# A change to a kernel

A Trainium2 kernel in raw Bass. Each change is traced through the code before it is run; then its result is given, and at the end why.

## The inputs

From the reference program:

~~~python
kernel_name = 'mk_macaron_d1_jaxref_r8_3406a5'
~~~

The reference program's inputs, by name, type and shape:

~~~text
L0_attn_x: float32 [4, 512, 128]
L0_attn_Wq: float32 [128, 1024]
L0_attn_Wk: float32 [128, 1024]
L0_attn_Wv: float32 [128, 1024]
L0_attn_Wo: float32 [1024, 128]
L0_ffn_router_w: float32 [128, 8]
L0_ffn_w1: float32 [8, 128, 128]
L0_ffn_w2: float32 [8, 128, 128]
L0_ffn_shared_gate_up: float32 [128, 256]
L0_ffn_shared_down: float32 [128, 128]
L0_ffn_shared_gate_w: float32 [128, 1]
~~~

## The kernel

This version passes the check below. Parts that the changes do not touch are left out, as marked.

~~~python
import concourse.bass as bass
from concourse import mybir
from contextlib import ExitStack
def macaron_kernel(nc, x_in, wq_in, wk_in, wv_in, wo_in, router_in, w1_in, w2_in, gate_up_in,
                   down_in, shared_gate_in, out):
    fp32 = mybir.dt.float32
    fp32r = mybir.dt.float32r
    int32 = mybir.dt.int32
    ALU = mybir.AluOpType
    ACT = mybir.ActivationFunctionType
    AX = mybir.AxisListType
    ds = bass.ds
    B, S, D = x_in.shape
    E, _, F = w1_in.shape
    HD = 64
    H = wq_in.shape[1] // HD
    BLK = 64
    P = 128
    QT = S // P
    NBLK = S // BLK
    PAIRS = H // 2
    UNITS = B * H
    NE = E + 1
    NH = NE + 1
    EPS = 1e-5
    RSQRT_SEED = float(0x5F3759DF)
    FAR = -3.0e38
    TINY = 2.0 ** -60
    TILES = B * QT
    CR = HD + 2 * NBLK
    ctx = ExitStack()
    with ctx:
        def sb(name, shape, dt=fp32):
            return ctx.enter_context(nc.sbuf_tensor(name, shape, dt))
        def sem(name):
            return ctx.enter_context(nc.semaphore(name))
# ... lines 37 to 39 left out
        w1_hi = sb("w1_hi", [D, NH * F], fp32r)
        w1_lo = sb("w1_lo", [D, NH * F], fp32r)
        w2 = sb("w2", [F, NE * D])
        router_hi = sb("router_hi", [D, P], fp32r)
        router_lo = sb("router_lo", [D, P], fp32r)
        wqkv = sb("wqkv", [D, 3, H * HD])
        wo = sb("wo", [2 * HD, PAIRS * D])
        oT = sb("oT", [2 * HD, B * PAIRS * S])
        w_raw = oT[:, 0:NH * F]
        router_raw = oT[:, 2048:2048 + P]
        sel_raw = oT[:, 4096:4096 + NE * P]
        block_raw = oT[HD:CR, 8192:8192 + S]
        xs_hi = sb("xs_hi", [D, S], fp32r)
        xs_lo = sb("xs_lo", [D, S], fp32r)
# ... lines 54 to 56 left out
        NU = 4
# ... lines 58 to 63 left out
        half = sb("half", [P, 2, 2 * NBLK, BLK // 2])
        pT = sb("pT", [P, QT, S])
        hid = e_sb[:, :, :].rearrange("p g (n s) -> p (g n) s", n=2)
        hc = pT
        logitT = pT[0:NE, :, :].rearrange("e b s -> e (b s)")
        xn = half[:, :, :, :].rearrange("p a b c -> p a (b c)")
        comb = xn[:, 0, :].rearrange("p (t e) -> p t e", e=32)
        rt = qk_pair[:, :, :].rearrange("p a (b c) -> p (a b) c", c=TILES * 16)
        ident = sb("ident", [P, P])
        sel = sb("sel", [P, NE * P], fp32r)
        combT = sb("combT", [P, B * S], fp32r)
        stats = sb("stats", [P, TILES, 6])
        rs = sb("rs", [P, 4, TILES])
        ones8 = sb("ones8", [P, TILES * E])
        reset0 = sb("reset0", [P, TILES * NBLK])
        reset1 = sb("reset1", [P, QT * NBLK])
        far0 = sb("far0", [P, QT * NBLK])
# ... lines 81 to 84 left out
        ctile = sb("ctile", [P, QT, CR])
        psA = ctx.enter_context(nc.psum_tensor("psA", [P, 4, S], fp32))
        psB = [ctx.enter_context(nc.psum_tensor(f"psB{n}", [P, S], fp32)) for n in range(2)]
        psY = ctx.enter_context(nc.psum_tensor("psY", [P, S], fp32))
        psM = ctx.enter_context(nc.psum_tensor("psM", [P, S], fp32))
        cb_banks = (psB[0], psB[1], psM)
        x_in_s = [sem(f"x_in_s{b}") for b in range(B)]; w_in_s = sem("w_in_s"); wa_in_s = sem("wa_in_s")
        r_zero_s = sem("r_zero_s"); r_in_s = sem("r_in_s")
        consts_s = sem("consts_s"); pool_step = sem("pool_step"); split_s = sem("split_s")
        dve_step = sem("dve_step")
        xn_s = sem("xn_s"); xT_ps = sem("xT_ps"); xT_hi_s = sem("xT_hi_s"); xT_lo_s = sem("xT_lo_s")
        logit_ps = sem("logit_ps"); logitT_s = sem("logitT_s"); lt_ps = sem("lt_ps")
        rexp_in = sem("rexp_in"); rexp_s = sem("rexp_s")
        comb_s = sem("comb_s"); combT_ps = sem("combT_ps"); combT_s = sem("combT_s")
        hid_ps = sem("hid_ps"); silu_s = sem("silu_s"); up_s = sem("up_s")
        cb_ps = sem("cb_ps"); hc_s = sem("hc_s"); y_ps = sem("y_ps"); x_s = sem("x_s")
        xs_s = sem("xs_s"); wqk_s = sem("wqk_s"); wv_s = sem("wv_s")
        q_ps = sem("q_ps"); q_hi_s = sem("q_hi_s"); q_lo_s = sem("q_lo_s")
        k_ps = sem("k_ps"); k_hi_s = sem("k_hi_s"); k_lo_s = sem("k_lo_s")
        v_ps = sem("v_ps"); v_s = sem("v_s"); qk0_s = sem("qk0_s"); qk1_s = sem("qk1_s")
# ... lines 105 to 111 left out
        QK_DMAS = 6
        FFN_LAG = 2
        def raw(ap):
            return ap.bitcast(fp32)
        def past(eng, semaphore, count):
            if not isinstance(count, int) or count > 0:
                eng.wait_ge(semaphore, count)
        TURNS = UNITS // NU
        def in_slots(eng, slot):
            for i in (-1, 0):
                for s in range(NU):
                    slot(i, s)
            with eng.Fori(1, TURNS - 1) as i:
                for s in range(NU):
                    slot(i, s)
            for s in range(NU):
                slot(TURNS - 1, s)
        def unit(i, k):
            return i * NU + k
        def pair(i, k):
            return i * (NU // 2) + k // 2
        def is_unit(u):
            return not isinstance(u, int) or 0 <= u < UNITS
        def is_pair(p):
            return not isinstance(p, int) or 0 <= p < UNITS // 2
        @block.sync
        def _(sp):
# ... lines 139 to 142 left out
            for n, w in enumerate((wq_in, wk_in, wv_in)):
                sp.dma_start(wqkv[:, n, :], w).then_inc(wa_in_s, 16)
            sp.dma_start(wo[:, :].rearrange("r (h d) -> r h d", d=D),
                         wo_in.rearrange("(h r) d -> r h d", r=2 * HD)).then_inc(wa_in_s, 16)
            def head_copies(n, h, p, done):
                rows = slice(h * HD, (h + 1) * HD)
                for to in range(2):
                    sp.dma_start(raw(q_hh[n][to * HD:(to + 1) * HD, :]), qk_pair[rows, 0, :])\
                      .then_inc(done, 16)
                sp.dma_start(raw(q_lc[n][0:HD, :]), qk_pair[rows, 1, :]).then_inc(done, 16)
                sp.dma_start(raw(k_hl[n][0:HD, :]), qk_pair[rows, 2, :]).then_inc(done, 16)
                sp.dma_start(raw(k_hb[n][0:HD, :]), qk_pair[rows, 2, :]).then_inc(done, 16)
                sp.dma_start(raw(k_hl[n][HD:2 * HD, :]), qk_pair[rows, 3, :]).then_inc(done, 16)
            def load_xs(b):
                sp.wait_ge(xT_hi_s, B + 1 + b)
                sp.wait_ge(xT_lo_s, B + 1 + b)
                sp.dma_start(raw(xs_hi[:, :]), raw(xT_hi[:, ds(b * S, S)])).then_inc(xs_s, 16)
                sp.dma_start(raw(xs_lo[:, :]), raw(xT_lo[:, ds(b * S, S)])).then_inc(xs_s, 16)
            def slot(i, s):
                u, p = unit(i, s), pair(i, s + NU)
                if is_pair(p):
                    if s % 2 == 0:
                        sp.wait_ge(k_lo_s, p + 1)
                    else:
                        past(sp, sT_ps, QT * (u + 1))
                    head_copies(s, s % 2, p, (qk0_s, qk1_s)[s % 2])
                if s == 2 and is_pair(pair(i, s + 2)) and not (isinstance(i, int) and i < 0):
                    sp.wait_ge(v_ps, pair(i, s + 2))
                    load_xs(unit(i, s + 2) // H)
            load_xs(0)
            in_slots(sp, slot)
            for b in range(B):
                sp.wait_ge(x_s, B + b + 1)
                sp.dma_start(out[b].rearrange("(t p) d -> p t d", p=P),
                             xv[:, b * QT:(b + 1) * QT, :]).then_inc(out_s, 16)
            sp.wait_ge(out_s, 16 * B)
        @block.gpsimd
        def _(pool):
            steps = [0]
            def step(ins):
                steps[0] += 1
                ins.then_inc(pool_step, 1)
                pool.wait_ge(pool_step, steps[0])
            pool.memset(router_raw, 0.0).then_inc(r_zero_s, 1)
            pool.wait_ge(r_zero_s, 1)
            for tile, value in ((ident[:, :], 0.0), (sel_raw, 0.0), (reset0[:, :], 1.0),
                                (reset1[:, :], 1.0), (ones8[:, :], 1.0), (far0[:, :], 0.0),
                                (raw(combT[:, :]), 0.0), (ctile[:, :, :], 0.0), (block_raw, 0.0)):
                step(pool.memset(tile, value))
            step(pool.affine_select(out=ident[:, :], in_=ident[:, :], compare_op=ALU.not_equal, fill=1.0,
                                    base=0, pattern=[[-1, P]], channel_multiplier=1))
            selv = sel_raw[0:2 * NE, :].rearrange("r (e f) -> r e f", f=P)
            for twin in range(2):
                step(pool.affine_select(out=selv, in_=selv, compare_op=ALU.not_equal, fill=1.0,
                                        base=twin * NE, pattern=[[1, NE], [0, P]],
                                        channel_multiplier=-1))
            blv = block_raw.rearrange("r (j k) -> r j k", k=BLK)
            for twin in range(2):
                step(pool.affine_select(out=blv, in_=blv, compare_op=ALU.not_equal, fill=1.0,
                                        base=twin * NBLK, pattern=[[1, NBLK], [0, BLK]],
                                        channel_multiplier=-1))
            for tile, at, value in ((reset0, 0, 0.0), (reset1, NBLK - 1, 0.0), (far0, 0, FAR)):
                tv = tile[:, :].rearrange("p (t j) -> p t j", j=NBLK)
                step(pool.memset(tv[:, :, at:at + 1], value))
            pool.tensor_copy(sel[:, :], sel_raw).then_inc(consts_s, 1)
            pool.wait_ge(consts_s, 1)
            for n in range(NU):
                pool.tensor_copy(k_hb[n][HD:CR, :], block_raw).then_inc(consts_s, 1)
                pool.wait_ge(consts_s, n + 2)
            def split_hi(p, which, used, done):
                past(pool, used, p)
                src = wqkv[:, which, ds((p % PAIRS) * P, P)]
                pool.tensor_copy(w_hi[:, which, :], src).then_inc(done, 1)
                pool.wait_ge(done, 2 * p + 1)
                return src
            def split_lo(src, which, done):
                pool.tensor_tensor(w_lo[:, which, :], src, raw(w_hi[:, which, :]), ALU.subtract)\
                    .then_inc(done, 1)
            QK, VV = slice(0, 2), slice(2, 3)
            def slot(i, s):
                n = unit(i, s + 2)
                if s % 2 == 1:
                    which, used, done, p = QK, k_ps, wqk_s, pair(i, s + 5)
                else:
                    which, used, done, p = VV, v_ps, wv_s, pair(i, s + 2)
                if is_pair(p):
                    src = split_hi(p, which, used, done)
                for g in range(2):
                    if is_unit(n):
                        pool.wait_ge(e_s, 2 * n + g + 1)
                        past(pool, bsum_s, 2 * n + g - 1)
                        ev = e_sb[:, g, :].rearrange("p (j k) -> p j k", k=BLK)
                        pool.tensor_tensor(half[:, g, :, :], ev[:, :, 0:BLK // 2],
                                           ev[:, :, BLK // 2:BLK], ALU.add).then_inc(half_s, 1)
                    if g == 0 and is_pair(p):
                        split_lo(src, which, done)
            pool.wait_ge(wa_in_s, 16 * 4)
            src = split_hi(0, QK, k_ps, wqk_s)
            split_lo(src, QK, wqk_s)
            in_slots(pool, slot)
        @block.scalar
        def _(act):
            act.wait_ge(r_zero_s, 1)
            act.dma_start(router_raw[:, 0:E], router_in).then_inc(r_in_s, 16)
            act.dma_start(router_raw[:, E:NE], shared_gate_in).then_inc(r_in_s, 16)
            act.dma_start(w_raw[:, 0:E * F].rearrange("d (e f) -> d e f", f=F),
                          w1_in.rearrange("e d f -> d e f")).then_inc(w_in_s, 16)
            act.dma_start(w_raw[:, E * F:NH * F], gate_up_in).then_inc(w_in_s, 16)
            act.dma_start(w2[:, 0:E * D].rearrange("f (e d) -> f e d", d=D),
                          w2_in.rearrange("e f d -> f e d")).then_inc(w_in_s, 16)
            act.dma_start(w2[:, E * D:NE * D], down_in).then_inc(w_in_s, 16)
            def turned(norm):
                for b in range(B):
                    act.wait_ge(xT_ps, B * norm + b + 1)
                    nc.scalar.activation(xT_hi[:, b * S:(b + 1) * S], psA[:, b, :], ACT.Copy)\
                        .then_inc(xT_hi_s, 1)
            def ffn(phase):
                turned(2 * phase)
                for b in range(B):
                    act.wait_ge(logit_ps, B * phase + b + 1)
                    nc.scalar.activation(logitT[:, b * S:(b + 1) * S], psB[b % 2][0:NE, :], ACT.Copy)\
                        .then_inc(logitT_s, 1)
                act.wait_ge(rexp_in, phase + 1)
                lv = rt[:, 1, :].rearrange("p (t e) -> p t e", e=16)
                nc.scalar.activation(lv[:, :, 0:E], lv[:, :, 0:E], ACT.Exp).then_inc(rexp_s, 1)
                nc.scalar.activation(lv[:, :, E:NE], lv[:, :, E:NE], ACT.Tanh, scale=0.5)\
                    .then_inc(rexp_s, 1)
                def silu(b, e):
                    g = b + B * phase
                    act.wait_ge(hid_ps, NH * g + e + 1)
                    past(act, hc_s, NE * g + e - 2)
                    nc.scalar.activation(hid[:, e % 3, :], psA[:, e % 4, :], ACT.Silu)\
                        .then_inc(silu_s, 1)
                def experts(b, first):
                    for e in range(NE):
                        silu(b, e)
                        if first and e == 0:
                            for k in range(B):
                                act.wait_ge(combT_ps, B * phase + k + 1)
                                nc.scalar.activation(combT[0:2 * NE, k * S:(k + 1) * S],
                                                     (psM, psY)[k % 2][0:2 * NE, :], ACT.Copy)\
                                    .then_inc(combT_s, 1)
                experts(0, True)
                with act.Fori(1, B) as b:
                    experts(b, False)
            act.wait_ge(w_in_s, 16 * 4)
            act.wait_ge(r_in_s, 32)
            nc.scalar.activation(router_hi[:, :], router_raw, ACT.Copy).then_inc(split_s, 1)
            nc.scalar.activation(w1_hi[:, :], w_raw, ACT.Copy).then_inc(split_s, 1)
            ffn(0)
            turned(1)
# ... lines 294 to 299 left out
            def slot(i, s):
                u, m, n = unit(i, s), unit(i, s + 1), unit(i, s + 2)
                def exps(g):
                    if is_unit(n):
                        act.wait_ge(nm_s, 2 * n + g + 1)
                        past(act, half_s, 2 * n + g - 1)
                        for q in (2 * g, 2 * g + 1):
                            ins = nc.scalar.activation(e_sb[:, g, (q % 2) * S:(q % 2 + 1) * S],
                                                       psA[:, q, :], ACT.Exp,
                                                       bias=nm[:, s % 2, q:q + 1])
                        ins.then_inc(e_s, 1)
                def weighted(k):
                    if is_unit(u):
                        act.wait_ge(sT_ps, QT * u + k + 1)
                        nc.scalar.activation(pT[:, k, :], psB[k % 2][:, :], ACT.Exp).then_inc(pT_s, 1)
                weighted(0)
                weighted(1)
                if is_unit(unit(i, s - 1)):
                    output(unit(i, s - 1), s - 1)
                p, pv = pair(i, s + 4), pair(i, s + 1)
                qk = s % 2 == 0 and is_pair(p)
                if qk:
                    act.wait_ge(q_ps, p + 1)
                    past(act, qk0_s, 16 * QK_DMAS * p)
                    past(act, qk1_s, 16 * QK_DMAS * p)
                    nc.scalar.activation(qk_pair[:, 0, :].bitcast(fp32r), psM[:, :], ACT.Copy,
                                         scale=HD ** -0.5).then_inc(q_hi_s, 1)
                if s % 2 == 1 and is_pair(pv):
                    act.wait_ge(v_ps, pv + 1)
                    nc.scalar.activation(v_st[(s // 2 + 1) % 2][:, :, :].rearrange("p t d -> p (t d)"),
                                         psM[:, :], ACT.Copy).then_inc(v_s, 1)
                exps(0)
                if is_unit(m):
                    act.wait_ge(ln_in, m + 1)
                    nc.scalar.activation(st[:, 2, :], st[:, 2, :], ACT.Ln).then_inc(ln_s, 1)
                weighted(2)
                weighted(3)
                exps(1)
                if is_unit(m):
                    act.wait_ge(cT_ps, m + 1)
                    nc.scalar.activation(q_lc[(s + 1) % NU][HD:CR, :], psA[HD:CR, 0, :], ACT.Copy)\
                        .then_inc(cT_s, 1)
                if qk:
                    act.wait_ge(k_ps, p + 1)
                    nc.scalar.activation(qk_pair[:, 2, :].bitcast(fp32r), psM[:, :], ACT.Copy)\
                        .then_inc(k_hi_s, 1)
            in_slots(act, slot)
            output(UNITS - 1, UNITS - 1)
            for b in range(B):
                act.wait_ge(zT_ps, b + 1)
                nc.scalar.activation(pT[:, b, :], psA[:, b, :], ACT.Copy).then_inc(zT_s, 1)
            ffn(1)
        @block.vector
        def _(dve):
            V = nc.vector
            base, at, turn = [0], [0], [None, 0]
            def post(ins):
                at[0] += 1
                ins.then_inc(dve_step, 1)
                return at[0]
            def need(mark):
                dve.wait_ge(dve_step, base[0] + mark if turn[0] is None
                            else turn[0] * turn[1] + (base[0] + mark))
            def step(ins):
                need(post(ins))
            def norm(phase, ready):
                for b in range(B):
                    ready(b)
                    for t in range(QT * b, QT * (b + 1)):
                        ins = V.bn_stats(stats[:, t, :], x[:, t * D:(t + 1) * D])
                step(ins)
                me, qe, mo, qo = (stats[:, :, k] for k in (1, 2, 4, 5))
                mean, var, y, a = (rs[:, k, :] for k in range(4))
                V.tensor_tensor(a, me, mo, ALU.subtract)
                V.tensor_tensor(mean, me, mo, ALU.add)
                step(V.tensor_tensor(var, qe, qo, ALU.add))
                V.scalar_tensor_tensor(a, a, 0.25, a, ALU.mult, ALU.mult)
                V.tensor_scalar(mean, mean, 0.5, None, ALU.mult)
                step(V.tensor_scalar(var, var, 1.0 / D, EPS, ALU.mult, ALU.add))
                step(V.tensor_tensor(var, var, a, ALU.add))
                step(V.tensor_scalar(y.bitcast(int32), var.bitcast(int32), -0.5, RSQRT_SEED,
                                     ALU.mult, ALU.add))
                for _ in range(3):
                    step(V.scalar_tensor_tensor(a, y, -0.5, var, ALU.mult, ALU.mult))
                    step(V.tensor_tensor(a, a, y, ALU.mult))
                    step(V.scalar_tensor_tensor(y, a, 1.5, y, ALU.add, ALU.mult))
                def lo(b):
                    dve.wait_ge(xT_hi_s, B * phase + b + 1)
                    V.tensor_tensor(xT_lo[:, b * S:(b + 1) * S], psA[:, b, :],
                                    raw(xT_hi[:, b * S:(b + 1) * S]), ALU.subtract)\
                     .then_inc(xT_lo_s, 1)
                for b in range(B):
                    if b >= 2:
                        dve.wait_ge(xT_ps, B * phase + b - 1)
                    for t in range(QT):
                        k = QT * b + t
                        ins = V.tensor_scalar(xn[:, b % 2, t * D:(t + 1) * D], x[:, k * D:(k + 1) * D],
                                              mean[:, k:k + 1], y[:, k:k + 1], ALU.subtract, ALU.mult)
                    ins.then_inc(xn_s, 1)
                    if b >= 1:
                        lo(b - 1)
                lo(B - 1)
            def router(phase):
                logit, ls, m, pc, sel1, sel2, w = (rt[:, n, :].rearrange("p (t e) -> p t e", e=16)
                                                   for n in range(7))
                flat = rt[:, 7, :]
                mask_f, count_f = flat[:, 0:TILES * E], flat[:, TILES * E:2 * TILES * E]
                mask = mask_f.rearrange("p (t e) -> p t e", e=E)
                count = count_f.rearrange("p (t e) -> p t e", e=E)
                def over_e(v):
                    return v.broadcast_to([P, TILES, E])
                dve.wait_ge(lt_ps, phase + 1)
                step(V.tensor_copy(logit[:, :, 0:NE],
                                   psM[:, 0:TILES * 16].rearrange("p (t e) -> p t e", e=16)[:, :, 0:NE]))
                step(V.tensor_reduce(m[:, :, 8:9], logit[:, :, 0:E], AX.X, ALU.max))
                V.tensor_copy(ls[:, :, E:NE], logit[:, :, E:NE])
                V.tensor_tensor(ls[:, :, 0:E], logit[:, :, 0:E], over_e(m[:, :, 8:9]), ALU.subtract)\
                 .then_inc(rexp_in, 1)
                step(V.tensor_tensor(w[:, :, 0:E], logit[:, :, 0:E], over_e(m[:, :, 8:9]), ALU.subtract))
                def first_of(dst):
                    step(V.tensor_tensor_scan(count_f, reset0[:, 0:TILES * E], mask_f, 0.0,
                                              ALU.mult, ALU.add))
                    step(V.scalar_tensor_tensor(dst[:, :, 0:E], count, 1.0, mask,
                                                ALU.is_equal, ALU.mult))
                step(V.tensor_scalar(mask, w[:, :, 0:E], 0.0, None, ALU.is_equal))
                first_of(sel1)
                step(V.scalar_tensor_tensor(w[:, :, 0:E], sel1[:, :, 0:E], FAR, w[:, :, 0:E],
                                            ALU.mult, ALU.add))
                step(V.tensor_reduce(m[:, :, 8:9], w[:, :, 0:E], AX.X, ALU.max))
                step(V.tensor_tensor(mask, w[:, :, 0:E], over_e(m[:, :, 8:9]), ALU.is_equal))
                first_of(sel2)
                step(V.tensor_tensor(sel1[:, :, 0:E], sel1[:, :, 0:E], sel2[:, :, 0:E], ALU.add))
                dve.wait_ge(rexp_s, 2 * phase + 2)
                step(V.tensor_reduce(m[:, :, 9:10], ls[:, :, 0:E], AX.X, ALU.add))
                step(V.reciprocal(m[:, :, 10:11], m[:, :, 9:10]))
                step(V.scalar_tensor_tensor(w[:, :, 0:E], ls[:, :, 0:E], 0.5, sel1[:, :, 0:E],
                                            ALU.mult, ALU.mult))
                V.tensor_tensor(w[:, :, 0:E], w[:, :, 0:E], over_e(m[:, :, 10:11]), ALU.mult)
                step(V.tensor_scalar(w[:, :, E:NE], ls[:, :, E:NE], 0.25, 0.25, ALU.mult, ALU.add))
                step(V.tensor_copy(comb[:, :, 0:NE].bitcast(fp32r), w[:, :, 0:NE]))
                V.tensor_tensor(comb[:, :, NE:2 * NE], w[:, :, 0:NE], comb[:, :, 0:NE],
                                ALU.subtract).then_inc(comb_s, 1)
            def ffn(phase, ready):
                def weigh(b, e):
                    g = b + B * phase
                    dve.wait_ge(silu_s, NE * g + e + 1)
                    src = hid[:, e % 3, :]
                    if e == NE - 1:
                        dve.wait_ge(hid_ps, NH * g + NH)
                        past(dve, hc_s, NE * g)
                        V.tensor_tensor(hid[:, 3, :], src, psA[:, (e + 1) % 4, :], ALU.mult)\
                         .then_inc(up_s, 1)
                        dve.wait_ge(up_s, g + 1)
                        src = hid[:, 3, :]
                    dve.wait_ge(cb_ps, NE * g + e + 1)
                    past(dve, y_ps, NE * g + e - 2)
                    V.tensor_tensor(hc[:, e % 3, :], src, cb_banks[e % 3][:, :], ALU.mult).then_inc(hc_s, 1)
                def add(b):
                    g = b + B * phase
                    dve.wait_ge(y_ps, NE * (g + 1))
                    xb = x[:, ds(b * (QT * D), QT * D)]
                    V.tensor_tensor(xb, xb, psY[:, :], ALU.add).then_inc(x_s, 1)
                norm(2 * phase, ready)
                router(phase)
                for e in range(NE):
                    weigh(0, e)
                with dve.Fori(1, B) as b:
                    for e in range(NE):
                        weigh(b, e)
                        if e == FFN_LAG - 1:
                            add(b - 1)
                add(B - 1)
            step(V.memset(rt[:, :, :], 0.0))
            dve.wait_ge(split_s, 2)
            V.tensor_tensor(router_lo[:, :], router_raw, raw(router_hi[:, :]), ALU.subtract)
            V.tensor_tensor(w1_lo[:, :], w_raw, raw(w1_hi[:, :]), ALU.subtract).then_inc(split_s, 1)
            ffn(0, lambda b: dve.wait_ge(x_in_s[b], 16))
            norm(1, lambda b: dve.wait_ge(x_s, b + 1))
            def tiles(ap):
                return ap.rearrange("p (t j) -> p t j", j=NBLK)
            def each(ap):
                return ap.rearrange("p (t o) -> p t o", o=1).broadcast_to([P, QT, NBLK])
            def slot(i, s):
                m, n = unit(i, s + 1), unit(i, s + 2)
                p = pair(i, s + 4)
                qk = s % 2 == 0 and is_pair(p)
                pm, dd, lsum, back, c = (st[:, k, :] for k in range(5))
                bmax_m, nm_m = bmax[:, (s + 1) % 2, :], nm[:, (s + 1) % 2, :]
                bmax_n, nm_n = bmax[:, s % 2, :], nm[:, s % 2, :]
                def sums(g):
                    dve.wait_ge(half_s, 2 * m + g + 1)
                    V.tensor_reduce(bsum[:, g * 2 * NBLK:(g + 1) * 2 * NBLK], half[:, g, :, :],
                                    AX.X, ALU.add).then_inc(bsum_s, 1)
                def maxima(g):
                    dve.wait_ge(s_ps, 2 * n + g + 1)
                    return post(V.tensor_reduce(
                        bmax_n[:, g * 2 * NBLK:(g + 1) * 2 * NBLK],
                        psA[:, 2 * g:2 * g + 2, :].rearrange("p t (j k) -> p (t j) k", k=BLK),
                        AX.X, ALU.max))
                def negated(g, mark):
                    need(mark)
                    V.tensor_reduce(nm_n[:, 2 * g:2 * g + 2], tiles(bmax_n)[:, 2 * g:2 * g + 2, :],
                                    AX.X, ALU.max, negate=True).then_inc(nm_s, 1)
                if is_unit(m):
                    sums(0)
                    m1 = post(V.tensor_tensor_scan(pm, far0[:, :], bmax_m, FAR, ALU.add, ALU.max))
                if is_unit(n):
                    m3 = maxima(0)
                if is_unit(m):
                    need(m1)
                    m2 = post(V.tensor_tensor(tiles(dd), tiles(pm), each(nm_m), ALU.add))
                if is_unit(n):
                    negated(0, m3)
                if is_unit(m):
                    sums(1)
                    dve.wait_ge(bsum_s, 2 * m + 2)
                    step(V.tensor_tensor_scan(lsum, reset0[:, 0:QT * NBLK], bsum[:, :], 0.0,
                                              ALU.mult, ALU.add))
                    V.tensor_scalar(lsum, lsum, TINY, None, ALU.max).then_inc(ln_in, 1)
                if qk:
                    dve.wait_ge(q_hi_s, p + 1)
                    V.scalar_tensor_tensor(qk_pair[:, 1, :].bitcast(fp32r), psM[:, :], HD ** -0.5,
                                           qk_pair[:, 0, :], ALU.mult, ALU.subtract)\
                     .then_inc(q_lo_s, 1)
                if is_unit(m):
                    dve.wait_ge(ln_s, m + 1)
                    need(m2)
                    step(V.tensor_tensor(lsum, lsum, dd, ALU.subtract))
                    step(V.tensor_tensor_scan(back[:, ::-1], reset1[:, ::-1], lsum[:, ::-1], 0.0,
                                              ALU.mult, ALU.add))
                    step(V.tensor_tensor(tiles(c), each(nm_m), tiles(back), ALU.subtract))
                    step(V.tensor_copy(ctile[:, :, HD:HD + NBLK].bitcast(fp32r), tiles(c)))
                    V.tensor_tensor(ctile[:, :, HD + NBLK:CR], tiles(c), ctile[:, :, HD:HD + NBLK],
                                    ALU.subtract).then_inc(c_s, 1)
                if is_unit(n):
                    m4 = maxima(1)
                    negated(1, m4)
                if qk:
                    dve.wait_ge(k_hi_s, p + 1)
                    V.tensor_tensor(qk_pair[:, 3, :].bitcast(fp32r), psM[:, :], qk_pair[:, 2, :],
                                    ALU.subtract).then_inc(k_lo_s, 1)
            SLOT_MARKS = 9
# ... lines 542 to 556 left out
            for b in range(B):
                dve.wait_ge(z_ps, b + 1)
                xb = x[:, b * (QT * D):(b + 1) * (QT * D)]
                V.tensor_tensor(xb, xb, psB[b % 2][:, :], ALU.add).then_inc(z_s, 1)
            ffn(1, lambda b: dve.wait_ge(z_s, b + 1))
        @block.tensor
        def _(pe):
            T = nc.tensor
            def three(o, w_hi_, w_lo_, r_hi, r_lo):
                T.matmul(o, w_hi_, r_hi, start=True, stop=False)
                T.matmul(o, w_hi_, r_lo, start=False, stop=False)
                return T.matmul(o, w_lo_, r_hi, start=False, stop=True)
            def turn_x(norm):
                for b in range(B):
                    pe.wait_ge(xn_s, B * norm + b + 1)
                    for t in range(QT):
                        ins = T.transpose(psA[:, b, t * P:(t + 1) * P], xn[:, b % 2, t * D:(t + 1) * D],
                                          ident[:, :])
                    ins.then_inc(xT_ps, 1)
            def ffn(phase):
                def hidden(b, j):
                    g = b + B * phase
                    if j >= 4:
                        pe.wait_ge(silu_s, NE * g + j - 3)
                    elif j == 1:
                        past(pe, up_s, g)
                    else:
                        past(pe, silu_s, NE * g)
                    three(psA[:, j % 4, :], w1_hi[:, j * F:(j + 1) * F], w1_lo[:, j * F:(j + 1) * F],
                          xT_hi[:, ds(b * S, S)], xT_lo[:, ds(b * S, S)]).then_inc(hid_ps, 1)
                def combine(b, e):
                    g = b + B * phase
                    past(pe, hc_s, NE * g + e - 2)
                    T.matmul(cb_banks[e % 3][:, :], sel[:, e * P:(e + 1) * P],
                             combT[:, ds(b * S, S)], start=True, stop=True).then_inc(cb_ps, 1)
                def second(b, e):
                    g = b + B * phase
                    pe.wait_ge(hc_s, NE * g + e + 1)
                    if e == 0:
                        past(pe, x_s, g)
                    for t in range(QT):
                        ins = T.matmul(psY[:, t * D:(t + 1) * D], hc[:, e % 3, t * P:(t + 1) * P],
                                       w2[:, e * D:(e + 1) * D], start=(e == 0 and t == 0),
                                       stop=(e == NE - 1 and t == QT - 1), skip_group_check=True)
                    ins.then_inc(y_ps, 1)
                def experts(b, first):
                    for e in range(NE):
                        if not (first and e < 4):
                            hidden(b, e)
                        if e == NE - 1:
                            hidden(b, NE)
                        combine(b, e)
                        if e >= FFN_LAG:
                            second(b, e - FFN_LAG)
                        elif not first:
                            second(b - 1, NE + e - FFN_LAG)
                turn_x(2 * phase)
                if phase == 0:
                    pe.wait_ge(split_s, 3)
                for b in range(B):
                    pe.wait_ge(xT_lo_s, 2 * B * phase + b + 1)
                    if b >= 2:
                        pe.wait_ge(logitT_s, B * phase + b - 1)
                    three(psB[b % 2][:, :], router_hi[:, :], router_lo[:, :],
                          xT_hi[:, b * S:(b + 1) * S], xT_lo[:, b * S:(b + 1) * S]).then_inc(logit_ps, 1)
                pe.wait_ge(logitT_s, B * (phase + 1))
                for t in range(TILES):
                    ins = T.transpose(psM[:, t * 16:t * 16 + NE], logitT[:, t * P:(t + 1) * P],
                                      ident[0:NE, 0:NE])
                ins.then_inc(lt_ps, 1)
                if phase == 0:
                    pe.wait_ge(w_in_s, 16 * 4)
                for j in range(4):
                    hidden(0, j)
                pe.wait_ge(comb_s, phase + 1)
                for b in range(B):
                    if b >= 2:
                        pe.wait_ge(combT_s, B * phase + b - 1)
                    for t in range(QT):
                        ins = T.transpose((psM, psY)[b % 2][0:2 * NE, t * P:(t + 1) * P],
                                          comb[:, b * QT + t, 0:2 * NE], ident[:, :])
                    ins.then_inc(combT_ps, 1)
                pe.wait_ge(combT_s, B * (phase + 1))
                experts(0, True)
                with pe.Fori(1, B) as b:
                    experts(b, False)
                for e in range(NE - FFN_LAG, NE):
                    second(B - 1, e)
            pe.wait_ge(consts_s, 1 + NU)
            ffn(0)
            turn_x(1)
            def slot(i, s):
                u, m, n = unit(i, s), unit(i, s + 1), unit(i, s + 2)
                tn, tu = (s + 2) % NU, s % NU
                def scores(g):
                    if not is_unit(n):
                        return
                    if g == 0:
                        pe.wait_ge((qk0_s, qk1_s)[s % 2], 16 * QK_DMAS * (pair(i, s + 2) + 1))
                    past(pe, e_s, 2 * n + g - 1)
                    for q in (2 * g, 2 * g + 1):
# ... lines 658 to 663 left out
                def scoresT(ks):
# ... lines 665 to 671 left out
                    for k in ks:
                        T.matmul(psB[k % 2][:, :], k_hb[tu][:, k * P:(k + 1) * P], q_lc[tu][:, :],
                                 start=False, stop=True).then_inc(sT_ps, 1)
                def pv(k):
                    if not is_unit(u):
                        return
                    rows = slice((s % 2) * HD, (s % 2 + 1) * HD)
                    if k == 0:
                        pe.wait_ge(v_s, pair(i, s) + 1)
                        past(pe, o_s, u - 1)
                    pe.wait_ge(pT_s, QT * u + k + 1)
# ... lines 683 to 688 left out
                def project(which, done):
                    at = ds((p // PAIRS) * S, S)
                    three(psM[:, :], w_hi[:, which, :], w_lo[:, which, :], xT_hi[:, at], xT_lo[:, at])\
                        .then_inc(done, 1)
# ... lines 693 to 747 left out
_INS = ['L0_attn_x', 'L0_attn_Wq', 'L0_attn_Wk', 'L0_attn_Wv', 'L0_attn_Wo', 'L0_ffn_router_w',
        'L0_ffn_w1', 'L0_ffn_w2', 'L0_ffn_shared_gate_up', 'L0_ffn_shared_down',
        'L0_ffn_shared_gate_w']
def kernel(**inputs):
# ... lines 752 to 757 left out
    for name in _INS:
        a = _np.ascontiguousarray(inputs[name])
        arrays[f"in_{name}"] = a
        args.append(nc.dram_tensor(f"in_{name}", a.shape, _mybir.dt.from_np(a.dtype),
                                   kind="ExternalInput").ap())
    shape = inputs['L0_attn_x'].shape
    args.append(nc.dram_tensor("out_x", shape, _mybir.dt.float32, kind="ExternalOutput").ap())
# ... lines 765 to 768 left out
~~~

## The check

Each version is built for the chip and then run in the instruction-level simulator with its race detector on. The run must end, and the outputs must be finite and agree with the reference within bounds. A version can fail by a data race, a semaphore race, a deadlock, NaN or inf, wrong values, a read of memory that it has not written, or a refusal by the build. The simulator fills memory that was never written with NaN and refuses most reads of bytes that still belong to an earlier tile.

## Change 1, to the kernel above

~~~diff
--- before.py
+++ after.py
@@ -47,7 +47,6 @@
         oT = sb("oT", [2 * HD, B * PAIRS * S])
         w_raw = oT[:, 0:NH * F]
         router_raw = oT[:, 2048:2048 + P]
-        sel_raw = oT[:, 4096:4096 + NE * P]
         block_raw = oT[HD:CR, 8192:8192 + S]
         xs_hi = sb("xs_hi", [D, S], fp32r)
         xs_lo = sb("xs_lo", [D, S], fp32r)
@@ -64,17 +63,13 @@
         half = sb("half", [P, 2, 2 * NBLK, BLK // 2])
         pT = sb("pT", [P, QT, S])
         hid = e_sb[:, :, :].rearrange("p g (n s) -> p (g n) s", n=2)
-        hc = pT
         logitT = pT[0:NE, :, :].rearrange("e b s -> e (b s)")
         xn = half[:, :, :, :].rearrange("p a b c -> p a (b c)")
-        comb = xn[:, 0, :].rearrange("p (t e) -> p t e", e=32)
         rt = qk_pair[:, :, :].rearrange("p a (b c) -> p (a b) c", c=TILES * 16)
+        comb = rt[:, 6, :].rearrange("p (t e) -> p t e", e=16)
         ident = sb("ident", [P, P])
-        sel = sb("sel", [P, NE * P], fp32r)
-        combT = sb("combT", [P, B * S], fp32r)
         stats = sb("stats", [P, TILES, 6])
         rs = sb("rs", [P, 4, TILES])
-        ones8 = sb("ones8", [P, TILES * E])
         reset0 = sb("reset0", [P, TILES * NBLK])
         reset1 = sb("reset1", [P, QT * NBLK])
         far0 = sb("far0", [P, QT * NBLK])
@@ -87,7 +82,7 @@
         psB = [ctx.enter_context(nc.psum_tensor(f"psB{n}", [P, S], fp32)) for n in range(2)]
         psY = ctx.enter_context(nc.psum_tensor("psY", [P, S], fp32))
         psM = ctx.enter_context(nc.psum_tensor("psM", [P, S], fp32))
-        cb_banks = (psB[0], psB[1], psM)
+        y_banks = (psY, psB[0], psB[1])
         x_in_s = [sem(f"x_in_s{b}") for b in range(B)]; w_in_s = sem("w_in_s"); wa_in_s = sem("wa_in_s")
         r_zero_s = sem("r_zero_s"); r_in_s = sem("r_in_s")
         consts_s = sem("consts_s"); pool_step = sem("pool_step"); split_s = sem("split_s")
@@ -95,9 +90,9 @@
         xn_s = sem("xn_s"); xT_ps = sem("xT_ps"); xT_hi_s = sem("xT_hi_s"); xT_lo_s = sem("xT_lo_s")
         logit_ps = sem("logit_ps"); logitT_s = sem("logitT_s"); lt_ps = sem("lt_ps")
         rexp_in = sem("rexp_in"); rexp_s = sem("rexp_s")
-        comb_s = sem("comb_s"); combT_ps = sem("combT_ps"); combT_s = sem("combT_s")
+        ident_s = sem("ident_s")
         hid_ps = sem("hid_ps"); silu_s = sem("silu_s"); up_s = sem("up_s")
-        cb_ps = sem("cb_ps"); hc_s = sem("hc_s"); y_ps = sem("y_ps"); x_s = sem("x_s")
+        y_ps = sem("y_ps"); x_s = sem("x_s")
         xs_s = sem("xs_s"); wqk_s = sem("wqk_s"); wv_s = sem("wv_s")
         q_ps = sem("q_ps"); q_hi_s = sem("q_hi_s"); q_lo_s = sem("q_lo_s")
         k_ps = sem("k_ps"); k_hi_s = sem("k_hi_s"); k_lo_s = sem("k_lo_s")
@@ -160,19 +155,19 @@
                 sp.dma_start(raw(xs_lo[:, :]), raw(xT_lo[:, ds(b * S, S)])).then_inc(xs_s, 16)
             def slot(i, s):
                 u, p = unit(i, s), pair(i, s + NU)
+                if s == 2 and is_pair(pair(i, s + 2)) and not (isinstance(i, int) and i < 0):
+                    sp.wait_ge(v_ps, pair(i, s + 2))
+                    load_xs(unit(i, s + 2) // H)
                 if is_pair(p):
                     if s % 2 == 0:
                         sp.wait_ge(k_lo_s, p + 1)
                     else:
                         past(sp, sT_ps, QT * (u + 1))
                     head_copies(s, s % 2, p, (qk0_s, qk1_s)[s % 2])
-                if s == 2 and is_pair(pair(i, s + 2)) and not (isinstance(i, int) and i < 0):
-                    sp.wait_ge(v_ps, pair(i, s + 2))
-                    load_xs(unit(i, s + 2) // H)
             load_xs(0)
             in_slots(sp, slot)
             for b in range(B):
-                sp.wait_ge(x_s, B + b + 1)
+                sp.wait_ge(x_s, NE * (B + b + 1))
                 sp.dma_start(out[b].rearrange("(t p) d -> p t d", p=P),
                              xv[:, b * QT:(b + 1) * QT, :]).then_inc(out_s, 16)
             sp.wait_ge(out_s, 16 * B)
@@ -185,17 +180,12 @@
                 pool.wait_ge(pool_step, steps[0])
             pool.memset(router_raw, 0.0).then_inc(r_zero_s, 1)
             pool.wait_ge(r_zero_s, 1)
-            for tile, value in ((ident[:, :], 0.0), (sel_raw, 0.0), (reset0[:, :], 1.0),
-                                (reset1[:, :], 1.0), (ones8[:, :], 1.0), (far0[:, :], 0.0),
-                                (raw(combT[:, :]), 0.0), (ctile[:, :, :], 0.0), (block_raw, 0.0)):
+            step(pool.memset(ident[:, :], 0.0))
+            pool.affine_select(out=ident[:, :], in_=ident[:, :], compare_op=ALU.not_equal, fill=1.0,
+                               base=0, pattern=[[-1, P]], channel_multiplier=1).then_inc(ident_s, 1)
+            pool.wait_ge(ident_s, 1)
+            for tile, value in ((reset0[:, :], 1.0), (reset1[:, :], 1.0), (far0[:, :], 0.0), (ctile[:, :, :], 0.0), (block_raw, 0.0)):
                 step(pool.memset(tile, value))
-            step(pool.affine_select(out=ident[:, :], in_=ident[:, :], compare_op=ALU.not_equal, fill=1.0,
-                                    base=0, pattern=[[-1, P]], channel_multiplier=1))
-            selv = sel_raw[0:2 * NE, :].rearrange("r (e f) -> r e f", f=P)
-            for twin in range(2):
-                step(pool.affine_select(out=selv, in_=selv, compare_op=ALU.not_equal, fill=1.0,
-                                        base=twin * NE, pattern=[[1, NE], [0, P]],
-                                        channel_multiplier=-1))
             blv = block_raw.rearrange("r (j k) -> r j k", k=BLK)
             for twin in range(2):
                 step(pool.affine_select(out=blv, in_=blv, compare_op=ALU.not_equal, fill=1.0,
@@ -204,11 +194,9 @@
             for tile, at, value in ((reset0, 0, 0.0), (reset1, NBLK - 1, 0.0), (far0, 0, FAR)):
                 tv = tile[:, :].rearrange("p (t j) -> p t j", j=NBLK)
                 step(pool.memset(tv[:, :, at:at + 1], value))
-            pool.tensor_copy(sel[:, :], sel_raw).then_inc(consts_s, 1)
-            pool.wait_ge(consts_s, 1)
             for n in range(NU):
                 pool.tensor_copy(k_hb[n][HD:CR, :], block_raw).then_inc(consts_s, 1)
-                pool.wait_ge(consts_s, n + 2)
+                pool.wait_ge(consts_s, n + 1)
             def split_hi(p, which, used, done):
                 past(pool, used, p)
                 src = wqkv[:, which, ds((p % PAIRS) * P, P)]
@@ -267,24 +255,16 @@
                 nc.scalar.activation(lv[:, :, 0:E], lv[:, :, 0:E], ACT.Exp).then_inc(rexp_s, 1)
                 nc.scalar.activation(lv[:, :, E:NE], lv[:, :, E:NE], ACT.Tanh, scale=0.5)\
                     .then_inc(rexp_s, 1)
-                def silu(b, e):
+                def experts(b):
                     g = b + B * phase
-                    act.wait_ge(hid_ps, NH * g + e + 1)
-                    past(act, hc_s, NE * g + e - 2)
-                    nc.scalar.activation(hid[:, e % 3, :], psA[:, e % 4, :], ACT.Silu)\
-                        .then_inc(silu_s, 1)
-                def experts(b, first):
                     for e in range(NE):
-                        silu(b, e)
-                        if first and e == 0:
-                            for k in range(B):
-                                act.wait_ge(combT_ps, B * phase + k + 1)
-                                nc.scalar.activation(combT[0:2 * NE, k * S:(k + 1) * S],
-                                                     (psM, psY)[k % 2][0:2 * NE, :], ACT.Copy)\
-                                    .then_inc(combT_s, 1)
-                experts(0, True)
+                        act.wait_ge(hid_ps, NH * g + e + 1)
+                        past(act, y_ps, NE * g + e - 2)
+                        nc.scalar.activation(hid[:, e % 3, :], psA[:, e % 4, :], ACT.Silu)\
+                            .then_inc(silu_s, 1)
+                experts(0)
                 with act.Fori(1, B) as b:
-                    experts(b, False)
+                    experts(b)
             act.wait_ge(w_in_s, 16 * 4)
             act.wait_ge(r_in_s, 32)
             nc.scalar.activation(router_hi[:, :], router_raw, ACT.Copy).then_inc(split_s, 1)
@@ -334,11 +314,11 @@
                     nc.scalar.activation(st[:, 2, :], st[:, 2, :], ACT.Ln).then_inc(ln_s, 1)
                 weighted(2)
                 weighted(3)
-                exps(1)
                 if is_unit(m):
                     act.wait_ge(cT_ps, m + 1)
                     nc.scalar.activation(q_lc[(s + 1) % NU][HD:CR, :], psA[HD:CR, 0, :], ACT.Copy)\
                         .then_inc(cT_s, 1)
+                exps(1)
                 if qk:
                     act.wait_ge(k_ps, p + 1)
                     nc.scalar.activation(qk_pair[:, 2, :].bitcast(fp32r), psM[:, :], ACT.Copy)\
@@ -400,8 +380,9 @@
                         lo(b - 1)
                 lo(B - 1)
             def router(phase):
-                logit, ls, m, pc, sel1, sel2, w = (rt[:, n, :].rearrange("p (t e) -> p t e", e=16)
-                                                   for n in range(7))
+                logit, ls, m, sel1, sel2 = (rt[:, n, :].rearrange("p (t e) -> p t e", e=16)
+                                            for n in range(5))
+                w = comb
                 flat = rt[:, 7, :]
                 mask_f, count_f = flat[:, 0:TILES * E], flat[:, TILES * E:2 * TILES * E]
                 mask = mask_f.rearrange("p (t e) -> p t e", e=E)
@@ -436,45 +417,43 @@
                                             ALU.mult, ALU.mult))
                 V.tensor_tensor(w[:, :, 0:E], w[:, :, 0:E], over_e(m[:, :, 10:11]), ALU.mult)
                 step(V.tensor_scalar(w[:, :, E:NE], ls[:, :, E:NE], 0.25, 0.25, ALU.mult, ALU.add))
-                step(V.tensor_copy(comb[:, :, 0:NE].bitcast(fp32r), w[:, :, 0:NE]))
-                V.tensor_tensor(comb[:, :, NE:2 * NE], w[:, :, 0:NE], comb[:, :, 0:NE],
-                                ALU.subtract).then_inc(comb_s, 1)
             def ffn(phase, ready):
-                def weigh(b, e):
+                def gate(b):
                     g = b + B * phase
-                    dve.wait_ge(silu_s, NE * g + e + 1)
-                    src = hid[:, e % 3, :]
-                    if e == NE - 1:
-                        dve.wait_ge(hid_ps, NH * g + NH)
-                        past(dve, hc_s, NE * g)
-                        V.tensor_tensor(hid[:, 3, :], src, psA[:, (e + 1) % 4, :], ALU.mult)\
-                         .then_inc(up_s, 1)
-                        dve.wait_ge(up_s, g + 1)
-                        src = hid[:, 3, :]
-                    dve.wait_ge(cb_ps, NE * g + e + 1)
-                    past(dve, y_ps, NE * g + e - 2)
-                    V.tensor_tensor(hc[:, e % 3, :], src, cb_banks[e % 3][:, :], ALU.mult).then_inc(hc_s, 1)
-                def add(b):
+                    dve.wait_ge(silu_s, NE * (g + 1))
+                    dve.wait_ge(hid_ps, NH * (g + 1))
+                    past(dve, y_ps, NE * g)
+                    V.tensor_tensor(hid[:, 3, :], hid[:, (NE - 1) % 3, :], psA[:, (NH - 1) % 4, :],
+                                    ALU.mult).then_inc(up_s, 1)
+                def add(b, e):
                     g = b + B * phase
-                    dve.wait_ge(y_ps, NE * (g + 1))
-                    xb = x[:, ds(b * (QT * D), QT * D)]
-                    V.tensor_tensor(xb, xb, psY[:, :], ALU.add).then_inc(x_s, 1)
+                    dve.wait_ge(y_ps, NE * g + e + 1)
+                    past(dve, x_s, NE * g + e)
+                    for t in range(QT):
+                        xt = x[:, ds(b * (QT * D) + t * D, D)]
+                        weight = comb[:, ds(b * QT + t, 1), e:e + 1].rearrange("p a e -> p (a e)")
+                        ins = V.scalar_tensor_tensor(xt, y_banks[e % 3][:, t * D:(t + 1) * D],
+                                                     weight, xt, ALU.mult, ALU.add)
+                    ins.then_inc(x_s, 1)
+                def experts(b):
+                    for e in range(NE):
+                        if e == NE - FFN_LAG - 1:
+                            gate(b)
+                        add(b, e)
                 norm(2 * phase, ready)
+                if phase == 0:
+                    dve.wait_ge(split_s, 2)
+                    V.tensor_tensor(router_lo[:, :], router_raw, raw(router_hi[:, :]), ALU.subtract)
+                    V.tensor_tensor(w1_lo[:, :], w_raw, raw(w1_hi[:, :]), ALU.subtract)\
+                     .then_inc(split_s, 1)
+                    dve.wait_ge(consts_s, NU)
                 router(phase)
-                for e in range(NE):
-                    weigh(0, e)
+                experts(0)
                 with dve.Fori(1, B) as b:
-                    for e in range(NE):
-                        weigh(b, e)
-                        if e == FFN_LAG - 1:
-                            add(b - 1)
-                add(B - 1)
+                    experts(b)
             step(V.memset(rt[:, :, :], 0.0))
-            dve.wait_ge(split_s, 2)
-            V.tensor_tensor(router_lo[:, :], router_raw, raw(router_hi[:, :]), ALU.subtract)
-            V.tensor_tensor(w1_lo[:, :], w_raw, raw(w1_hi[:, :]), ALU.subtract).then_inc(split_s, 1)
             ffn(0, lambda b: dve.wait_ge(x_in_s[b], 16))
-            norm(1, lambda b: dve.wait_ge(x_s, b + 1))
+            norm(1, lambda b: dve.wait_ge(x_s, NE * (b + 1)))
             def tiles(ap):
                 return ap.rearrange("p (t j) -> p t j", j=NBLK)
             def each(ap):
@@ -584,20 +563,18 @@
                         past(pe, silu_s, NE * g)
                     three(psA[:, j % 4, :], w1_hi[:, j * F:(j + 1) * F], w1_lo[:, j * F:(j + 1) * F],
                           xT_hi[:, ds(b * S, S)], xT_lo[:, ds(b * S, S)]).then_inc(hid_ps, 1)
-                def combine(b, e):
-                    g = b + B * phase
-                    past(pe, hc_s, NE * g + e - 2)
-                    T.matmul(cb_banks[e % 3][:, :], sel[:, e * P:(e + 1) * P],
-                             combT[:, ds(b * S, S)], start=True, stop=True).then_inc(cb_ps, 1)
                 def second(b, e):
                     g = b + B * phase
-                    pe.wait_ge(hc_s, NE * g + e + 1)
-                    if e == 0:
-                        past(pe, x_s, g)
+                    if e < NE - 1:
+                        pe.wait_ge(silu_s, NE * g + e + 1)
+                        src = hid[:, e % 3, :]
+                    else:
+                        pe.wait_ge(up_s, g + 1)
+                        src = hid[:, 3, :]
+                    past(pe, x_s, NE * g + e - 2)
                     for t in range(QT):
-                        ins = T.matmul(psY[:, t * D:(t + 1) * D], hc[:, e % 3, t * P:(t + 1) * P],
-                                       w2[:, e * D:(e + 1) * D], start=(e == 0 and t == 0),
-                                       stop=(e == NE - 1 and t == QT - 1), skip_group_check=True)
+                        ins = T.matmul(y_banks[e % 3][:, t * D:(t + 1) * D], src[:, t * P:(t + 1) * P],
+                                       w2[:, e * D:(e + 1) * D], start=True, stop=True)
                     ins.then_inc(y_ps, 1)
                 def experts(b, first):
                     for e in range(NE):
@@ -605,7 +582,6 @@
                             hidden(b, e)
                         if e == NE - 1:
                             hidden(b, NE)
-                        combine(b, e)
                         if e >= FFN_LAG:
                             second(b, e - FFN_LAG)
                         elif not first:
@@ -619,32 +595,22 @@
                         pe.wait_ge(logitT_s, B * phase + b - 1)
                     three(psB[b % 2][:, :], router_hi[:, :], router_lo[:, :],
                           xT_hi[:, b * S:(b + 1) * S], xT_lo[:, b * S:(b + 1) * S]).then_inc(logit_ps, 1)
+                for j in range(4):
+                    hidden(0, j)
                 pe.wait_ge(logitT_s, B * (phase + 1))
                 for t in range(TILES):
                     ins = T.transpose(psM[:, t * 16:t * 16 + NE], logitT[:, t * P:(t + 1) * P],
                                       ident[0:NE, 0:NE])
                 ins.then_inc(lt_ps, 1)
-                if phase == 0:
-                    pe.wait_ge(w_in_s, 16 * 4)
-                for j in range(4):
-                    hidden(0, j)
-                pe.wait_ge(comb_s, phase + 1)
-                for b in range(B):
-                    if b >= 2:
-                        pe.wait_ge(combT_s, B * phase + b - 1)
-                    for t in range(QT):
-                        ins = T.transpose((psM, psY)[b % 2][0:2 * NE, t * P:(t + 1) * P],
-                                          comb[:, b * QT + t, 0:2 * NE], ident[:, :])
-                    ins.then_inc(combT_ps, 1)
-                pe.wait_ge(combT_s, B * (phase + 1))
                 experts(0, True)
                 with pe.Fori(1, B) as b:
                     experts(b, False)
                 for e in range(NE - FFN_LAG, NE):
                     second(B - 1, e)
-            pe.wait_ge(consts_s, 1 + NU)
+            pe.wait_ge(ident_s, 1)
             ffn(0)
             turn_x(1)
+            pe.wait_ge(consts_s, NU)
             def slot(i, s):
                 u, m, n = unit(i, s), unit(i, s + 1), unit(i, s + 2)
                 tn, tu = (s + 2) % NU, s % NU
~~~

### Trace

1. Hunks in order.
- `sel_raw` is removed. `hc`, `sel`, `combT` and `ones8` go, and `comb` moves from `half` to `rt[:, 6, :]`, a view of `qk_pair`.
- `cb_banks` becomes `y_banks = (psY, psB[0], psB[1])`. Semaphores `comb_s`, `combT_ps`, `combT_s`, `cb_ps`, `hc_s` go and `ident_s` comes.
- SP: `load_xs` moves ahead of `head_copies`, and the output waits on `x_s` scale by NE.
- Pool: `ident` is built first with `ident_s`, and `consts_s` now totals NU.
- ACT: silu waits on `y_ps`, the combT copies go, and the cT copy moves before `exps(1)`.
- DVE: `w = comb`, `weigh` is replaced by `gate` plus a weighted `add` per expert, the splits move after `norm`, and a wait on `consts_s` is added.
- PE: `combine` goes, `second` reads `hid` and writes `y_banks`, `hidden(0, j)` comes earlier, and the `w_in_s` wait goes.

2. Sizes. `rt` uses index 7 and `qk_pair` holds four rows of S. `xv`, `xn` and the tile layout fit S = 512, QT = 4, TILES = 16, B = 4, so each `rt` row is 256 wide. `mask_f` and `count_f` fill `2 * TILES * E`, and `m` keeps its scratch at columns 8 to 10, so E = 8, NE = 9, NH = 10. NE is divisible by 3, so `e % 3` continues the rotation from one b to the next.

3. Does anything clobber `comb`? The router rows are now 0 to 4 plus 7, while `comb` is row 6, which was `w` before. The last router writes are `w[:, :, 0:E]` and then a stepped write of `w[:, :, E:NE]`. The engine is a strict FIFO and the step waits for the later one, so adds read settled weights. In phase 0, ACT writes `qk_pair` only after `q_ps`, which needs xT of norm 1. That needs `xn_s`, posted by DVE after all its adds. In phase 1 the router writes the same rows as before. Closed.

4. Weight values: 0.5 * exp * mask / sum for experts, and 0.25 * tanh + 0.25 for the shared one. These were the values split into hi and lo and broadcast before. Row scaling now happens after the second matmul, on tokens: `y_banks[...][:, t*D:...]` has token partitions, and `comb[:, b*QT+t, e]` is per token. The scaling commutes with the matmul over F. Correct.

5. Operands. `scalar_tensor_tensor(xt, psum, weight, xt, mult, add)` has one PSUM tensor, one SBUF tensor and a [P,1] pointer scalar in fp32. The Trainium skill allows at most one tensor input from PSUM on VectorE, and pointer scalars do not count. In the Fori the scalar has a register offset. The Trainium skill does not say whether a pointer scalar may be register-addressed; no printed line refuses it. The matmul reads `hid`, a view of `e_sb`, whose declaration is left out; `w2` is fp32, and pool and DVE read the view without `raw`.

6. `y_banks` rotation with N = 9g + e. `second` waits `x_s >= N - 2`, which means add N-3 finished, the previous owner of that bank. For g=0, e=3 it waits 1, and add 0 read psY. For g=1, e=0 it waits 7, and add 6 (6 % 3 = 0) is done. For the last, g=7, e=8, it waits 69, and add N-3 = 68 is done. Each t writes with `start=True`, and the bank bits are cleared, but nothing accumulates across instructions, so the other slices keep their data.

7. First use of psB in a phase: the logits in psB are read by ACT, and PE waits `logitT_s >= B*(phase+1)` before `experts`. psY in phase 1: its attention readers precede the z work, which DVE and ACT pass before the logits. After ffn(0), PE waits `xn_s` of norm 1, which follows every DVE add, before psB, psY or psM are rewritten.

8. `hid` slots. ACT writes N after `y_ps >= N - 2`, so second(N-3) is done. Expert 8 is different: slot 2 is read by `gate`, and PE reads slot 3. ACT next writes slot 2 at e=2 of g+1, waiting `y_ps >= 9(g+1)`, so second(8) is done, and that waited `up_s >= g+1`. Slot 3 is rewritten after `y_ps >= 9g`. Closed.

9. psA banks. `hidden` j=9 uses bank 1, last held by j=5, and waits `silu_s >= 9g+6`. The next g's j=1 waits `up_s >= g`, and j=0, 2, 3 wait `silu_s >= 9g`. The early `hidden(0, 0..3)` overwrite the xT banks; all four `xT_lo_s` waits stand in front, and each lo followed the hi copy. Closed.

10. Can gate deadlock? DVE in batch g does adds 0 to 5, then waits for silu 8 and hid_ps 10(g+1). Silu 8 needs `y_ps >= 9g+6`, which is second(5). PE does second(5) at e=7, needing `x_s >= 9g+3`. Then come hidden(8) (silu_s 9g+5), hidden(9) (9g+6), and only then second(6), with `x_s >= 9g+4`. All of this is available from adds 0 to 5. Then second(7) needs 9g+5, and second(8) needs 9g+6 plus `up_s`. Next batch: hidden(0), second(7), hidden(1) waiting on `up_s`, second(8). No dependence returns to DVE's gate. For the last batch the tail issues second(7) and second(8). No cycle.

11. Is x itself raced? Add N waits `x_s >= N`, the completion of the earlier group's last t, so each tile's read sees the prior write. `norm(1)` waits 9(b+1), and the output waits 9(4+b+1), at most 72, which is the total 8*9. Matches.

12. Removed waits. `w_in_s` on PE: w1 is covered by `split_s >= 3`, and w2 is read after `silu_s`, posted by ACT after its own `w_in_s` wait. DVE needs `reset0` in the router: `consts_s >= NU` now covers it, and far0 and ctile too. PE takes `ident_s` for transposes and `consts_s` before slots, covering `k_hb`. Pool's waits n+1 match the four increments.

13. Start-up order: DVE norm(0) needs x, xT_ps (PE after `ident_s`) and xT_hi_s (ACT after its own splits). None waits on DVE's later `split_s`. PE waits `split_s >= 3` only after `turn_x`. No cycle.

14. SP move: at (i,2) the wait is `v_ps >= 2i+2`, the V projection of pair 2i+1, which ACT consumes at slot (i,1). That slot's scores need pair 2i+1, copied by SP at (i-1,3). No cycle. The `xs` overwrite keeps its same v_ps guard, and the head copies keep k_lo_s.

15. ACT move: the cT copy is now before `exps(1)`. DVE posts `c_s` before `maxima(1)`, and its inputs are `ln_s` and sums of m, all earlier. cT writes psA bank 0, free after `exps(0)`. Would PE need `exps(1)` of n before the cT transpose? The printed `scores(1)` waits `e_s >= 2n`, the previous unit. PE's slot body is left out, so this rests on the printed lines, which give no cycle. The target `q_lc[(s+1)%NU]` had its readers four units earlier.

16. Marks: `step` counts come from `at`, neither `gate` nor `add` posts inside the Fori, and so the DVE step arithmetic stays consistent.

17. Weighing: no fault is found. The riskiest new access is the bank-rotated psum read by `add` against `second`, closed by `past(pe, x_s, NE * g + e - 2)`. Residual doubt lies in the register-offset scalar at build, and in the unseen PE slot order around cT. The forecast is a pass.

Verdict before the run: it passes the check (chance of passing: 80 in 100).

### Result

The version passed the check.

## Why change 1 passed

A near version failed with a data race:

~~~text
RaceCondition: Single-core race (core 0)
READ(reset0) without proper synchronization with prior op WRITE(reset0) which is Pool instruction #9, but this READ is only synchronized with Pool instructions through #8.
Prior Instruction I-212 :  PL Memset wait:S[ident_s]>=1 out=[dt.float32@reset0_set:[[128, 128], [1, 128]]] mode=Const constant=1065353216  update:S[pool_step]++1
[cut]
~~~

From that version to this one:

~~~diff
--- before.py
+++ after.py
@@ -71,5 +71,4 @@
         stats = sb("stats", [P, TILES, 6])
         rs = sb("rs", [P, 4, TILES])
-        ones8 = sb("ones8", [P, TILES * E])
         reset0 = sb("reset0", [P, TILES * NBLK])
         reset1 = sb("reset1", [P, QT * NBLK])
@@ -186,6 +185,5 @@
                                base=0, pattern=[[-1, P]], channel_multiplier=1).then_inc(ident_s, 1)
             pool.wait_ge(ident_s, 1)
-            for tile, value in ((reset0[:, :], 1.0), (reset1[:, :], 1.0), (ones8[:, :], 1.0),
-                                (far0[:, :], 0.0), (ctile[:, :, :], 0.0), (block_raw, 0.0)):
+            for tile, value in ((reset0[:, :], 1.0), (reset1[:, :], 1.0), (far0[:, :], 0.0), (ctile[:, :, :], 0.0), (block_raw, 0.0)):
                 step(pool.memset(tile, value))
             blv = block_raw.rearrange("r (j k) -> r j k", k=BLK)
@@ -449,4 +447,5 @@
                     V.tensor_tensor(w1_lo[:, :], w_raw, raw(w1_hi[:, :]), ALU.subtract)\
                      .then_inc(split_s, 1)
+                    dve.wait_ge(consts_s, NU)
                 router(phase)
                 experts(0)
~~~

The change lets the transposes on TensorE start early: PE now waits only `pe.wait_ge(ident_s, 1)` before `ffn(0)`, and its `consts_s` wait stands after `turn_x(1)`. In the passing kernel before the change, `pe.wait_ge(consts_s, 1 + NU)` stood ahead of `ffn(0)`. VectorE reached the router only through PE's `lt_ps`, so that wait also ordered the `reset0` fills before `first_of` read them.

With only `ident_s` behind that chain, VectorE is ordered after the `ident` build and nothing later. The near version's message says this: the memset of `reset0`, which itself waits `S[ident_s]>=1`, is Pool instruction #9, and the read is synchronized only through #8. The reader is very likely the scan `V.tensor_tensor_scan(count_f, reset0[:, 0:TILES * E], ...)`; the cut text does not print it.

The deciding line is `dve.wait_ge(consts_s, NU)` before `router(phase)`. Pool reaches its `k_hb` copies only after `step` has waited for each fill, the zeroing of `reset0` column 0 included, so the fourth increment implies all of them. Pool's setup up to that point waits on nothing from VectorE, so no cycle arises. The rule, that a read on one engine needs a semaphore path from a write on another engine, comes from the message and the code. The near version on a chip: not run.

The trace in hindsight. The forecast was right. Step 12 decided it: it names `reset0` in the router and closes it with `consts_s >= NU`, though step 17 ranks the PSUM rotation as the riskiest access. Step 3 is false in "ACT writes `qk_pair` only after `q_ps`": ACT also writes `rt[:, 1, :]`, a view of `qk_pair`, with Exp and Tanh after `rexp_in`; that is row 1, so `comb` in row 6 is untouched. The result settles for the build and simulator the register-offset scalar doubted in step 5 and the slot order doubted in step 15. Steps 7 and 15 leaned on left-out attention lines.

To carry over. When an early wait on one engine is narrowed to a smaller semaphore, list every constant that other engines reached through that wait, and find for each reader a new wait that follows its last write.
